# A change to a kernel

A Trainium2 kernel in Tile. Each change is traced through the code before it is run; then its result is given, and at the end why.

## The inputs

From the reference program:

~~~python
kernel_name = 'mk_gps_d2_gnn_r16_9b443a'
~~~

The reference program's inputs, by name, type and shape:

~~~text
x: float32 [625, 1024]
src: int32 [10000]
dst: int32 [10000]
L0_gnn_rms_w: float32 [1024]
L0_gnn_W_down: float32 [1024, 256]
L0_gnn_Wl: float32 [256, 256]
L0_gnn_Wr: float32 [256, 256]
L0_gnn_att: float32 [4, 64]
L0_gnn_W_up: float32 [256, 1024]
L0_mix_W_q: float32 [1024, 1024]
L0_mix_b_q: float32 [1024]
L0_mix_W_k: float32 [1024, 1024]
L0_mix_b_k: float32 [1024]
L0_mix_W_v: float32 [1024, 1024]
L0_mix_b_v: float32 [1024]
L0_mix_W_o: float32 [1024, 1024]
L0_mix_b_o: float32 [1024]
L0_ffn_w_gate: float32 [256, 1024]
L0_ffn_w_up: float32 [256, 1024]
L0_ffn_w_down: float32 [1024, 256]
L1_gnn_W_self0: float32 [1024, 1024]
L1_gnn_W_neigh0: float32 [1024, 1024]
L1_gnn_b0: float32 [1024]
L1_gnn_W_self1: float32 [1024, 1024]
L1_gnn_W_neigh1: float32 [1024, 1024]
L1_gnn_b1: float32 [1024]
L1_mix_Wq: float32 [1024, 1024]
L1_mix_bq: float32 [1024]
L1_mix_Wk: float32 [1024, 1024]
L1_mix_bk: float32 [1024]
L1_mix_Wv: float32 [1024, 1024]
L1_mix_bv: float32 [1024]
L1_mix_Wo: float32 [1024, 1024]
L1_mix_bo: float32 [1024]
L1_ffn_g1: float32 [1024]
L1_ffn_g2: float32 [1024]
L1_ffn_Wq: float32 [1024, 1024]
L1_ffn_Wkc: float32 [256, 1024]
L1_ffn_Wvc: float32 [256, 1024]
L1_ffn_Wo: float32 [1024, 1024]
L1_ffn_Wr: float32 [8, 1024]
L1_ffn_expert_bias: float32 [8]
L1_ffn_sW1: float32 [1024, 1024]
L1_ffn_sW2: float32 [1024, 1024]
L1_ffn_sW3: float32 [1024, 1024]
L1_ffn_eW1: float32 [8, 1024, 1024]
L1_ffn_eW2: float32 [8, 1024, 1024]
L1_ffn_eW3: float32 [8, 1024, 1024]
~~~

## The kernel

This version passes the check below. Parts that the changes do not touch are left out, as marked.

~~~python
from contextlib import ExitStack
import concourse.bass as bass
import concourse.tile as tile
from concourse import mybir
from concourse.masks import make_identity
from concourse._compat import with_exitstack
# ... lines 7 to 12 stand in the diff
AX = mybir.AxisListType
PSUM = bass.MemoryType.PSUM
DRAM = bass.MemoryType.DRAM
N = 625
NT = 5
P = 125
NP = 626
HN = 313
E = 10000
ET = E // P
EN = -(-E // 128)
EF = E // 128
ER = E - EF * 128
D = 1024
KC = D // 128
# ... lines 28 to 40 left out
def attempt(ctx: ExitStack, tc: tile.TileContext, w: dict, out: bass.AP, shifted: bool):
    nc = tc.nc
    const = ctx.enter_context(tc.tile_pool(name="const", bufs=1))
    dram = ctx.enter_context(tc.tile_pool(name="dram", bufs=1, space=DRAM))
    psums = []
    def ps1(name):
        pool, n = psums[-1]
        return pool.tile([128, 512], FP, tag="ps1", name=name, bufs=n)
    def ps2(name):
        return psums[-1][0].tile([128, 2, 512], FP, tag="ps2", name=name, bufs=3)
    ident = const.tile([128, 128], FP, name="ident")
    make_identity(nc, ident)
# ... lines 53 to 56 left out
    ones = const.tile([128, 128], FP, name="ones")
    nc.vector.memset(ones, 1.0)
# ... lines 59 to 62 left out
    inside = const.tile([128, 2], FP, name="inside")
    nc.vector.memset(inside, 1.0)
    def test(col, src, n, pool):
        p, f = src.shape
        lo = pool.tile([128, n], FP, tag="lo", name="lo", bufs=1)[0:p, 0:f]
        hi = pool.tile([128, n], FP, tag="hi", name="hi", bufs=1)[0:p, 0:f]
        nc.vector.tensor_scalar(lo, src, LEAST, None, op0=ALU.is_ge)
        nc.vector.tensor_scalar(hi, src, MOST, None, op0=ALU.is_le)
        nc.vector.tensor_tensor(lo, lo, hi, op=ALU.mult)
        nc.vector.tensor_reduce(inside[0:p, col:col + 1], lo, AX.X, ALU.min)
    turn = [0]
    def copy(dst, src):
        turn[0] ^= 1
        if turn[0]:
            nc.vector.tensor_copy(dst, src)
        else:
            nc.scalar.activation(dst, src, AF.Copy)
    def rows(pool, src, lo, n, tag, bufs=2):
        t = pool.tile([128, n], FP, tag=tag, name=tag, bufs=bufs)
        nc.sync.dma_start(out=t, in_=src[:, lo:lo + n].to_broadcast([128, n]))
        return t
    class Half:
        def __init__(self, pool, src, c, tag="w", padded=None):
            v = src.rearrange("(k p) n -> p k n", p=128)
            self.parts = []
            for i in range(2):
                t = pool.tile([128, 4, 512], FP, tag=tag, name="w", padded_shape=padded)
                nc.sync.dma_start(out=t, in_=v[:, 4 * i:4 * i + 4, c * 512:(c + 1) * 512])
                self.parts.append(t)
        def __call__(self, k, lo=0, n=512):
            return self.parts[k // 4][:, k % 4, lo:lo + n]
    def group(dst, pairs):
        for i, (lhsT, rhs) in enumerate(pairs):
            nc.tensor.matmul(dst, lhsT=lhsT, rhs=rhs, start=(i == 0), stop=(i == len(pairs) - 1))
    def feat(name, pairs):
        p = ps2(name)
        for h in range(2):
            group(p[:, h, :HN], [(a, b[:, h * HN:(h + 1) * HN]) for a, b in pairs])
        return p[:, :, :HN]
    def halves(ap):
        return ap.rearrange("p (h n) -> p h n", h=2)
    def nodes(t):
        return slice(t * P, (t + 1) * P)
    def pad(T):
        nc.vector.memset(T[:, :, N:NP], 0.0)
    def transpose_in(T, t, src, finish=None):
        for h in range(2):
            p = ps1("ptr").rearrange("p (c n) -> p c n", c=4)
            for c in range(4):
                k = 4 * h + c
                nc.tensor.transpose(p[:, c, :P], src[:, k * 128:(k + 1) * 128], ident[:P, :P])
            dst = T[:, 4 * h:4 * h + 4, nodes(t)]
            if finish is None:
                copy(dst, p[:, :, :P])
            else:
                finish(dst, p[:, :, :P], h)
    def rows_dma(eng, dst, src):
        eng.dma_start(out=dst[0:112], in_=src[0:112])
# ... lines 121 to 127 stand in the diff
            self.open = []
        def __call__(self, prep=None, pe=None, after=None, after2=None):
            if prep is not None:
                prep()
            for steps in self.open:
                if steps:
                    steps.pop(0)()
            self.open = [steps for steps in self.open if steps]
            if pe is not None:
                pe()
            self.open.append([f for f in (after, after2) if f is not None])
# ... lines 139 to 142 left out
    wpool = graph.enter_context(tc.tile_pool(name="w", bufs=6))
    big = graph.enter_context(tc.tile_pool(name="big", bufs=2))
    midp = graph.enter_context(tc.tile_pool(name="mid", bufs=4))
    mixed_up = graph.enter_context(ExitStack())
    mix = mixed_up.enter_context(tc.tile_pool(name="mix", bufs=1))
    hand = graph.enter_context(ExitStack())
    hand.enter_context(tc.manual_schedule(engines={
# ... lines 150 to 152 left out
    hold = {}
    def mid(shape, name):
        return midp.tile(shape, FP, tag="mid", name=name)
    def bigT(name):
        return big.tile([128, KC, NP], FP, tag="big", name=name, padded_shape=[128, KC, 640])
    class LinearAttention:
        def __init__(self, xnT, names, bq, work, rows_on):
            self.xnT, self.names, self.work, self.rows_on = xnT, names, work, rows_on
            self.bq = mix.tile([128, KC], FP, tag="bq", name="bq", bufs=2)
            rows_on.dma_start(out=self.bq, in_=bq)
            self.kv = []
        def bias(self, src, c, tag):
            t = mix.tile([128, 512], FP, tag=tag, name=tag, bufs=1)
            self.rows_on.dma_start(out=t, in_=src[:, c * 512:(c + 1) * 512].to_broadcast([128, 512]))
            return t
        def half(self, c):
            Wk, bk, Wv, bv = (w[n] for n in self.names[1:])
            self.wk, self.wv = Half(wpool, Wk, c), Half(wpool, Wv, c)
            self.bk, self.bv = self.bias(bk, c, "bk_t"), self.bias(bv, c, "bv_t")
            self.kf = mid([P, NT, 512], "kf")
            self.v = mid([P, NT, 4, 129], "v")
            nc.gpsimd.memset(self.v[:, :, :, 128:129], 1.0)
            self.kv.append(mix.tile([128, 4, 256], FP, tag="kv", name="kv", bufs=2))
        def key(self, t):
            kf, bk, wk = self.kf, self.bk, self.wk
            def pe():
                hold["pk", t] = ps1("pk")
                group(hold["pk", t][:P], [(self.xnT[:, k, nodes(t)], wk(k)) for k in range(KC)])
            def after():
                kb = mix.tile([P, 512], FP, tag="kb", name="kb", bufs=1)
                nc.vector.tensor_tensor(kb, hold.pop(("pk", t))[:P], bk[:P], op=ALU.add)
                ke = mix.tile([P, 512], FP, tag="ke", name="ke", bufs=1)
                nc.scalar.activation(ke, kb, AF.Exp)
                nc.scalar.activation(kb, kb, AF.Relu)
                hold["k", t] = ke, kb
            def after2():
                ke, kb = hold.pop(("k", t))
                nc.vector.scalar_tensor_tensor(kf[:, t, :], ke, 1.0, kb, op0=ALU.min, op1=ALU.add)
            do(None, pe, after, after2)
            self.work(6.9)
        def value(self, t):
            v, bv, wv = self.v, self.bv, self.wv
            def pe():
                hold["pv", t] = ps1("pv")
                group(hold["pv", t][:P], [(self.xnT[:, k, nodes(t)], wv(k)) for k in range(KC)])
            def after():
                nc.vector.tensor_tensor(v[:, t, :, 0:128],
                                        hold.pop(("pv", t))[:P].rearrange("p (a b) -> p a b", a=4),
                                        bv[:P].rearrange("p (a b) -> p a b", a=4), op=ALU.add)
            do(None, pe, after)
            self.work(6.9)
        def states(self):
            kf, v, kv = self.kf, self.v, self.kv[-1]
            def state(a):
                def pe():
                    hold["pkv", a] = ps1("pkv")
                    group(hold["pkv", a][:, :129], [(kf[:, t, a * 128:(a + 1) * 128], v[:, t, a, :])
                                                    for t in range(NT)])
                def after():
                    pkv = hold.pop(("pkv", a))
                    nc.vector.tensor_tensor(kv[:, a, 0:128], pkv[:, 0:128], blockmask, op=ALU.mult)
                    ks = mix.tile([128, 1], FP, tag="ks", name="ks", bufs=2)
                    nc.vector.tensor_copy(ks, pkv[:, 128:129])
                    nc.vector.tensor_scalar(kv[:, a, 128:256], blockmask, ks, None, op0=ALU.mult)
# ... lines 217 to 219 left out
        def query(self, m):
            if m % 4 == 0:
                self.wq = Half(wpool, w[self.names[0]], m // 4)
            wq = self.wq
            def pe():
                hold["pq"] = feat("pq", [(wq(k, m % 4 * 128, 128), self.xnT[:, k, :]) for k in range(KC)])
            def after():
                pq = hold["pq"]
                qe = mix.tile([128, NP], FP, tag="qe", name="qe", bufs=1)
                nc.scalar.activation(halves(qe), pq, AF.Exp, bias=self.bq[:, m:m + 1])
                qf = mix.tile([128, NP], FP, tag="qf", name="qf", bufs=2)
                nc.scalar.activation(halves(qf), pq, AF.Relu, bias=self.bq[:, m:m + 1])
                nc.vector.scalar_tensor_tensor(qf, qe, 1.0, qf, op0=ALU.min, op1=ALU.add)
                hold["qf", m] = qf
            do(None, pe, after)
            self.work(8.5)
        def answer(self, m, oT):
            kv, a = self.kv[m // 4], m % 4
            def pe():
                hold["pdo"] = [feat("pd", [(kv[:, a, 128:256], hold["qf", m])]),
                               feat("po", [(kv[:, a, 0:128], hold["qf", m])])]
            def after():
                pd, po = hold["pdo"]
                z = mix.tile([128, NP], FP, tag="qe", name="z", bufs=1)
                nc.vector.tensor_scalar(halves(z), pd, 1e-6, None, op0=ALU.add)
                nc.vector.reciprocal(z, z)
                nc.vector.tensor_tensor(halves(oT[:, m, :]), po, halves(z), op=ALU.mult)
            do(None, pe, after)
            self.work(3.5)
    with ExitStack() as st0:
        main = st0.enter_context(tc.tile_pool(name="l0", bufs=1))
        goT = main.tile([128, 2, N], FP, name="goT")
        xl1 = main.tile([P, NT, 4, 65], FP, name="xl1")
        table = dram.tile([128 * 3080, 4], FP, name="table")
        tview = table[0:N * N, :].rearrange("(u p d) h -> p u (d h)", u=NT, p=P)
        xnT = bigT("xnT")
        with ExitStack() as edges:
            pool = edges.enter_context(tc.tile_pool(name="l0e", bufs=1))
            psA = edges.enter_context(ExitStack())
            psums.append((psA.enter_context(tc.tile_pool(name="psA", bufs=1, space=PSUM)), 3))
            xin = big.tile([P, NT, D], FP, tag="big", name="xin")
# ... lines 261 to 263 left out
            for dst, name in ((si, "src"), (di, "dst")):
# ... lines 265 to 270 left out
            wd = wpool.tile([128, KC, 256], FP, tag="w", name="wd")
# ... lines 272 to 274 left out
            wlr = wpool.tile([128, 2, 512], FP, tag="w", name="wlr")
# ... lines 276 to 278 left out
            nc.scalar.dma_start(out=att, in_=w["att"].to_broadcast([128, 256]))
            places = pool.tile([128, NP], HF, name="places")
            nc.gpsimd.iota(places, pattern=[[1, NP]], base=0, channel_multiplier=0,
                           allow_small_or_imprecise_dtypes=True)
            none = pool.tile([128, 440], FP, name="none")
            nc.gpsimd.memset(none, FAR if shifted else 0.0)
# ... lines 285 to 289 left out
            def edge_numbers():
                for dst, src in ((sf, si), (df, di)):
                    nc.vector.memset(dst[:, EF:EN], -1.0)
                    nc.vector.tensor_copy(dst[:, 0:EF], src[:, 0:EF])
                    nc.vector.tensor_copy(dst[0:ER, EF:EN], src[0:ER, EF:EN])
                nc.vector.tensor_scalar(up, df, float(HN), None, op0=ALU.is_ge)
                nc.vector.scalar_tensor_tensor(dm, up, -float(HN), df, op0=ALU.mult, op1=ALU.add)
                nc.vector.tensor_scalar(up, up, 4095.0, 1.0, op0=ALU.mult, op1=ALU.add)
                row, col = (df, sf) if shifted else (sf, df)
                nc.vector.scalar_tensor_tensor(at, row, float(N), col, op0=ALU.mult, op1=ALU.add)
# ... lines 300 to 304 left out
            def one_hot():
                t = part["done"] + len(made_ahead)
                slot = ring[:, t % 10, :]
                od, os = slot[:, 0:HN + 1], slot[:, HN + 1:HN + 1 + NP]
                nc.vector.tensor_scalar(od, places[:, 0:HN + 1], dm[:, t:t + 1], up[:, t:t + 1],
                                        op0=ALU.is_equal, op1=ALU.mult)
                nc.vector.tensor_scalar(os, places, sf[:, t:t + 1], None, op0=ALU.is_equal)
                made_ahead.append((od, os))
            def count():
# ... lines 314 to 320 left out
                    hold["hot"] = made_ahead.pop(0)
                    part["done"] += 1
                def pe():
                    od, os = hold["hot"]
                    if t == lo:
                        part["pc"] = psums[-1][0].tile([128, NT, 512], FP, tag="pct", name="pct", bufs=1)
                    for j in range(NT):
                        nc.tensor.matmul(part["pc"][:P, j, :HN], lhsT=os[:, nodes(j)],
                                         rhs=od[:, :HN], start=(t == lo), stop=(t == hi - 1))
                def decode():
                    for j in range(0, NT, 2):
# ... lines 332 to 350 stand in the diff
            xlr = mid([P, NT, 512], "xlr")
            xl_d = dram.tile([N, 256], FP, name="xl_d")
            xr_d = dram.tile([N, 256], FP, name="xr_d")
            mv = pool.tile([P, NT, 2], FP, name="mv")
            rstd = pool.tile([P, NT], FP, name="rstd")
            r0 = pool.tile([P, NT], FP, name="r0")
            def norm(t):
                st = pool.tile([P, 2, 6], FP, tag="st", name="st", bufs=2)
                for h in range(2):
                    nc.vector.bn_stats(st[:, h, :], xin[:, t, h * 512:(h + 1) * 512])
# ... lines 361 to 364 left out
                nc.vector.tensor_scalar(xin[:, t, :], xin[:, t, :], mv[:, t, 0:1], rs,
                                        op0=ALU.subtract, op1=ALU.mult)
# ... lines 367 to 373 left out
            def down(t):
                def pe():
                    pd = hold["pd", t] = ps1("pxd").rearrange("p (c n) -> p c n", c=4)
                    for c in range(2):
                        group(pd[:, c, :P], [(wd[:, k, c * 128:(c + 1) * 128], xnT[:, k, nodes(t)])
                                             for k in range(KC)])
                def after():
                    hold["xdT", t] = pool.tile([128, 2, P], FP, tag="xdT", name="xdT", bufs=2)
                    nc.vector.tensor_copy(hold["xdT", t], hold.pop(("pd", t))[:, 0:2, :P])
                do(None, pe, after)
            def left_right(t):
                def pe():
                    hold["pl", t] = ps1("plr")
                    xdT = hold.pop(("xdT", t))
                    group(hold["pl", t][:P], [(xdT[:, k, :], wlr[:, k, :]) for k in range(2)])
                def after():
                    nc.scalar.activation(xlr[:, t, :], hold.pop(("pl", t))[:P], AF.Identity, scale=r0[:, t:t + 1])
                    rows_dma(nc.scalar, xl_d.rearrange("(t p) e -> t p e", p=P)[t], xlr[:, t, 0:256])
                    rows_dma(nc.gpsimd, xr_d.rearrange("(t p) e -> t p e", p=P)[t], xlr[:, t, 256:512])
# ... lines 393 to 398 left out
            nc.vector.tensor_tensor(wd[:, 4:KC, :], wd[:, 4:KC, :],
                                    rw[:, 4:KC].unsqueeze(2).to_broadcast([128, 4, 256]), op=ALU.mult)
# ... lines 401 to 416 left out
            ring = big.tile([128, 10, 940], BF, tag="big", name="ring", padded_shape=[128, 10, 1024])
# ... lines 418 to 420 left out
            nc.sync.dma_start(out=table.rearrange("(p a b) h -> p a (b h)", p=128, a=28),
                              in_=none.unsqueeze(1).to_broadcast([128, 28, 440]))
            def score(dst, m, n, p):
                nc.vector.scalar_tensor_tensor(m, m, 0.2, m, op0=ALU.mult, op1=ALU.max)
                nc.vector.tensor_tensor(m, m, att[0:p].unsqueeze(1).to_broadcast([p, n, 256]), op=ALU.mult)
                nc.vector.tensor_reduce(dst, m.rearrange("p t (h e) -> p t h e", h=4), AX.X, ALU.add)
                if not shifted:
# ... lines 428 to 433 left out
            def gather(g, j):
# ... lines 435 to 437 left out
                if j < n:
                    for dst, src, ix in ((ab[g][0], xl_d, si), (ab[g][1], xr_d, di)):
                        nc.gpsimd.indirect_dma_start(
                            out=dst[0:p, j, :], out_offset=None, in_=src[:, :],
# ... lines 442 to 455 left out
            own = pool.tile([P, NT, 4], FP, name="own")
            diagonal = table[0:N * (N + 1), :].rearrange("(s d) h -> s d h", d=N + 1)[:, 0, :]
            def self_loops(t):
                m = pool.tile([P, 1, 256], FP, tag="xd", name="gs", bufs=1)
                nc.vector.tensor_tensor(m[:, 0, :], xlr[:, t, 0:256], xlr[:, t, 256:512], op=ALU.add)
                score(own[:, t:t + 1, :], m, 1, P)
                nc.vector.tensor_copy(xl1[:, t, :, 0:64], xlr[:, t, 0:256].rearrange("p (h e) -> p h e", h=4))
                rows_dma(nc.scalar, diagonal[nodes(t), :], own[:, t, :])
# ... lines 464 to 480 left out
            for c in range(2):
# ... lines 482 to 490 left out
                states.append(lin.states())
# ... lines 492 to 498 left out
            psB = ctx.enter_context(tc.tile_pool(name="psB", bufs=1, space=PSUM, reuse_waits="tile"))
            psums.append((psB, 2))
            oT = bigT("oT")
            wo, raw = [], []
# ... lines 503 to 521 left out
        xpool = ctx.enter_context(tc.tile_pool(name="xpool", bufs=1, side="right", reuse_waits="tile"))
        x = xpool.tile([P, NT, D], FP, name="x")
        late = st0.enter_context(tc.tile_pool(name="l0r", bufs=1, reuse_waits="tile"))
# ... lines 525 to 537 left out
            def after():
                nc.vector.tensor_scalar(wmean, hold["pm"][:, 0:3], 1.0 / (256 * D), 1e-5, op0=ALU.mult, op1=ALU.max)
                nc.vector.reciprocal(wscale, wmean)
# ... lines 541 to 554 left out
                        nc.tensor.matmul(hold["px", t][:P, c, :], lhsT=oT[:, k, nodes(t)], rhs=wo[c](k),
                                         start=(k == 0), stop=False)
# ... lines 557 to 572 left out
                sc = mix.tile([P, NP], FP, tag="qe", name="sc", bufs=1)[:, 0:N].unsqueeze(2)
# ... lines 574 to 592 left out
            def after():
                pg4 = hold["pg"]
                nc.vector.tensor_scalar(dens[:, t, :], pg4[:P, :, 64], 1e-16 if shifted else 1e-30, None, op0=ALU.add)
                den = late.tile([P, 4], FP, tag="den", name="den", bufs=2)
                nc.vector.reciprocal(den, dens[:, t, :])
                go = hold["go"] = late.tile([P, 4, 64], FP, tag="go", name="go", bufs=1)
                nc.vector.tensor_tensor(go, pg4[:P, :, 0:64],
                                        den.unsqueeze(2).to_broadcast([P, 4, 64]), op=ALU.mult)
# ... lines 601 to 607 left out
            def after():
                nc.scalar.activation(goT[:, :, nodes(t)], hold["pt"][:, 0:2, :P], AF.Copy)
            do(None, pe, after)
        def up_again(t):
            px = hold.pop(("px", t))
            def pe():
                for c in range(2):
                    for k in range(2):
                        nc.tensor.matmul(px[:P, c, :], lhsT=goT[:, k, nodes(t)],
                                         rhs=wu[:, k, c * 512:(c + 1) * 512], start=False, stop=(k == 1))
            def after():
                nc.vector.tensor_tensor(x[:, t, :].rearrange("p (c n) -> p c n", c=2), px[:P],
                                        x[:, t, :].rearrange("p (c n) -> p c n", c=2), op=ALU.add)
# ... lines 621 to 623 left out
        mv1 = mix.tile([P, NT, 2], FP, name="mv1")
        rs1 = mix.tile([P, NT], FP, name="rs1")
# ... lines 626 to 634 left out
        def quantise(dst, src, r):
            nc.vector.tensor_reduce(r, src, AX.X, ALU.max, apply_absolute_value=True)
# ... lines 637 to 639 left out
            nc.vector.tensor_scalar(dst, src, sx, MAGIC, op0=ALU.mult, op1=ALU.add)
        def ffn(t):
            room = late.tile([128, 1536], FP, tag="room", name="room", bufs=1)
            xq = room[:P, 0:D]
            qT = room[:, D:D + KC * 64].bitcast(BF).rearrange("p (k n) -> p k n", k=KC)
            sg = room[:P, 0:256]
            hT = room[:, 256:384].bitcast(BF).rearrange("p (k n) -> p k n", k=2)
            def p1():
                stats(t, mv0, rs0)
                nc.vector.tensor_scalar(xq, x[:, t, :], mv0[:, t, 0:1], rs0[:, t:t + 1],
                                        op0=ALU.subtract, op1=ALU.mult)
                quantise(xq, xq, rx[:, t:t + 1])
            def f1():
                def pe():
                    for h in range(2):
                        p = ps1("ptr").rearrange("p (c n) -> p c n", c=4)
                        for c in range(4):
                            k = 4 * h + c
                            nc.tensor.transpose(p[:, c, :P], xq[:, k * 128:(k + 1) * 128], ident[:P, :P])
                        nc.vector.tensor_scalar(qT[:, 4 * h:4 * h + 4, 0:P], p[:, :, :P], MAGIC, None,
                                                op0=ALU.subtract)
                do(None, pe)
            def f2():
                def pe():
                    hold["pgu"] = ps1("pgu")
                    group(hold["pgu"][:P], [(qT[:, k, 0:P], gu[:, k, :]) for k in range(KC)])
                def after():
                    pgu = hold["pgu"]
                    rgu = late.tile([P, 2], FP, tag="rgu", name="rgu", bufs=2)
                    nc.vector.tensor_scalar(rgu, wmean[:P, 0:2], rx[:, t:t + 1], None, op0=ALU.mult)
                    nc.vector.tensor_scalar(rgu[:, 0:1], rgu[:, 0:1], 0.5, None, op0=ALU.mult)
                    nc.scalar.activation(sg, pgu[:P, 0:256], AF.Tanh, scale=rgu[:, 0:1])
                    nc.vector.scalar_tensor_tensor(sg, sg, 1.0, pgu[:P, 0:256], op0=ALU.add, op1=ALU.mult)
                    nc.vector.tensor_tensor(rgu[:, 1:2], rgu[:, 0:1], rgu[:, 1:2], op=ALU.mult)
                    nc.vector.scalar_tensor_tensor(sg, pgu[:P, 256:512], rgu[:, 1:2], sg, op0=ALU.mult, op1=ALU.mult)
                    quantise(sg, sg, rh[:, t:t + 1])
                do(None, pe, after)
            def f3():
                def pe():
                    hold["ph"] = ps1("phT").rearrange("p (c n) -> p c n", c=4)
                    for c in range(2):
                        nc.tensor.transpose(hold["ph"][:, c, :P], sg[:, c * 128:(c + 1) * 128], ident[:P, :P])
                def after():
                    nc.vector.tensor_scalar(hT[:, :, 0:P], hold["ph"][:, 0:2, :P], MAGIC, None, op0=ALU.subtract)
                do(None, pe, after)
            def f4():
                def pe():
                    hold["pdn"] = [ps1("pdn") for c in range(2)]
                    for c in range(2):
                        group(hold["pdn"][c][:P], [(hT[:, k, 0:P], dn[:, k, c * 512:(c + 1) * 512])
                                                   for k in range(2)])
                def after():
                    rd = late.tile([P, 1], FP, tag="rd", name="rd", bufs=2)
                    nc.vector.tensor_scalar(rd, wmean[:P, 2:3], rh[:, t:t + 1], None, op0=ALU.mult)
                    for c in range(2):
                        xc = x[:, t, c * 512:(c + 1) * 512]
                        nc.vector.scalar_tensor_tensor(xc, hold["pdn"][c][:P], rd, xc, op0=ALU.mult, op1=ALU.add)
                do(None, pe, after)
            def p5():
                stats(t, mv1, rs1)
                nc.vector.tensor_scalar(xq, x[:, t, :], mv1[:, t, 0:1], rs1[:, t:t + 1],
                                        op0=ALU.subtract, op1=ALU.mult)
# ... lines 702 to 730 left out
        for p in range(NT + 2):
# ... lines 732 to 744 left out
            if p == 0:
                xnT1 = bigT("xnT1")
                nc.gpsimd.memset(xnT1[:, :, N:NP], 0.0)
# ... lines 748 to 751 left out
            for t in range(2 * p, min(2 * p + 2, NT)):
                for c in range(2):
                    xc = x[:, t, c * 512:(c + 1) * 512]
                    nc.vector.tensor_tensor(xc, xc, bo[c][:P], op=ALU.add)
# ... lines 756 to 762 left out
                spacer(p, 1)
            if p < NT:
                turn_sums(p)
            if 1 <= p <= NT:
                made_of[p - 1][3]()
            do()
            if p < NT:
                up_again(p)
            if 1 <= p <= NT:
                made_of[p - 1][4]()
        for f, t in kv_pieces:
# ... lines 774 to 793 stand in the diff
    for f in states[0]:
        f()
    lin1.value(0)
    degrees()
# ... lines 798 to 805 stand in the diff
        f()
    xnh = []
    for m in range(KC):
        if m + 1 < KC:
# ... lines 810 to 820 stand in the diff
        for t in range(NT):
            nc.gpsimd.tensor_tensor(x[:, t, :], x[:, t, :], b_t[:P], op=ALU.add)
    meanT = []
    for k in range(KC):
# ... lines 825 to 834 stand in the diff
        if m % 4 == 0:
            ws, wn = Half(wpool, w["W_self0"], m // 4), Half(wpool, w["W_neigh0"], m // 4)
            hT.append(mid([128, 4, NP], "hT"))
        a = m % 4
        def pe():
            hold["ph"] = feat("ph", [(ws(k, a * 128, 128), xnT1[:, k, :]) for k in range(KC)]
                              + [(wn(k, a * 128, 128), meanT[k // 4][:, k % 4, :]) for k in range(KC)])
# ... lines 842 to 863 stand in the diff
        g = g_t[:, which, 4 * h:4 * h + 4].unsqueeze(2).to_broadcast([128, 4, n])
        nc.vector.tensor_tensor(dst, src, g, op=ALU.mult)
    g_t = few.tile([128, 2, KC], FP, name="g_t")
    nc.gpsimd.dma_start(out=g_t[:, 0, :], in_=w["g1"])
    nc.gpsimd.dma_start(out=g_t[:, 1, :], in_=w["g2"])
    zero = pool.tile([128, 256], FP, name="zero")
    nc.gpsimd.memset(zero, 0.0)
    for k in range(4):
        nc.gpsimd.dma_start(out=rows_d[N:N + 1, k * 256:(k + 1) * 256], in_=zero[0:1, :])
    for b in range(NB_MIN, NB):
        nc.gpsimd.dma_start(out=y_d[b * 128:(b + 1) * 128, :].rearrange("p (a n) -> p a n", a=4),
                            in_=zero.unsqueeze(1).to_broadcast([128, 4, 256]))
    nxT = pool.tile([128, KC, NP], FP, name="nxT")
    nc.gpsimd.memset(nxT[:, :, N:NP], 0.0)
    mv2 = few.tile([P, NT, 2], FP, name="mv2")
    rs2 = few.tile([P, NT], FP, name="rs2")
    r1 = few.tile([P, NT], FP, name="r1")
    r2 = few.tile([P, NT], FP, name="r2")
    def norm_rows(t):
# ... lines 883 to 887 left out
        nc.scalar.activation(rs, mv2[:, t, 1:2], AF.Sqrt, bias=eps_ln[:P], scale=1.0)
        nc.vector.reciprocal(rs, rs)
        nc.vector.scalar_tensor_tensor(rr, mv2[:, t, 1:2], rs, rs, op0=ALU.mult, op1=ALU.mult)
        nc.scalar.activation(rr, rr, AF.Sqrt, bias=eps_6[:P], scale=1.0)
        nc.vector.reciprocal(rr, rr)
        nc.vector.tensor_tensor(rr, rr, rs, op=ALU.mult)
        xs = hold["xs", t] = pool.tile([P, D], FP, tag="xs", name="xs", bufs=2)
        nc.vector.tensor_scalar(xs, x[:, t, :], mv2[:, t, 0:1], rr, op0=ALU.subtract, op1=ALU.mult)
    def turn_rows(T, t, which):
        xs = hold.pop(("xs", t))
# ... lines 898 to 918 stand in the diff
    wkc = wpool.tile([128, KC, 256], FP, tag="w", name="wkc")
    nc.sync.dma_start(out=wkc, in_=w["Wkc"].rearrange("(k p) n -> p k n", p=128))
    wvc = wpool.tile([128, KC, 256], FP, tag="w", name="wvc")
    nc.sync.dma_start(out=wvc, in_=w["Wvc"].rearrange("(k p) n -> p k n", p=128))
    wq = [Half(wpool, w["Wq"], c) for c in range(2)]
    def value(t):
        def pe():
            hold["pv"] = ps1("pvc")
            group(hold["pv"][:P, :256], [(nxT[:, k, nodes(t)], wvc[:, k, :]) for k in range(KC)])
        do(None, pe, lambda: copy(vc[:, t, :], hold["pv"][:P, :256]))
    def in_halves(name, pairs, dst):
        def piece(h):
            def pe():
                if h == 0:
                    hold[name] = ps2(name)
                group(hold[name][:, h, :HN], [(a, b[:, h * HN:(h + 1) * HN]) for a, b in pairs])
            do(None, pe, (lambda: copy(halves(dst), hold[name][:, :, :HN])) if h else None)
        return piece
    def query(head, a):
        dst = qT[head % 2][:, a, :]
        return in_halves(f"pq{a}", [(wq[head // 2](k, (2 * (head % 2) + a) * 128, 128), nxT[:, k, :])
                                    for k in range(KC)], dst)
    qT = []
    for i in range(2):
        qT.append(mid([128, 2, NP], "qT"))
    keys = [in_halves(f"pkc{a}", [(wkc[:, k, a * 128:(a + 1) * 128], nxT[:, k, :]) for k in range(KC)],
                      kcT[:, a, :]) for a in range(2)]
    q0 = [query(0, a) for a in range(2)]
    keys[0](0)
    norm_rows(NT - 1)
    keys[1](0)
    q0[0](0)
    turn_rows(nxT, NT - 1, 0)
    for t in range(3):
        value(t)
    keys[0](1)
    keys[1](1)
    do()
    nc.vector.tensor_copy(kcT[:, :, N:NP], kcT[:, :, 0:1])
    q0[0](1)
    q0[1](0)
    q0[1](1)
# ... lines 961 to 963 left out
    pT = big.tile([128, NT, D], FP, tag="big", name="pT")[:P, :, 0:NP]
    nc.gpsimd.memset(pT[:, :, N:NP], 0.0)
    def score(head, t):
        q = qT[head % 2]
        def pe():
            psc = hold["psc", t] = ps2("psc")
            for h in range(2):
                group(psc[:P, h, :HN], [(q[:, a, nodes(t)], kcT[:, a, h * HN:(h + 1) * HN]) for a in range(2)])
        def after():
            psc = hold.pop(("psc", t))[:P, :, :HN]
            mx = pool.tile([P, 1], FP, tag="mx", name="mx", bufs=2)
            nc.vector.tensor_reduce(mx, psc, AX.XY, ALU.max)
            nc.vector.tensor_scalar(mx, mx, -1.0 / 16.0, None, op0=ALU.mult)
            pr = pool.tile([P, NP], FP, tag="pr", name="pr", bufs=3)
            den = pool.tile([P, 1], FP, tag="den", name="den", bufs=3)
            nc.scalar.activation(halves(pr), psc, AF.Exp, bias=mx, scale=1.0 / 16.0, accum_out=den)
            hold["pr", t] = pr, den
        def after2():
            pr, den = hold["pr", t]
            nc.vector.tensor_tensor(den, den, pr[:, N:NP], op=ALU.subtract)
# ... lines 984 to 986 left out
    def turn_scores(t):
        def pe():
            pr, _ = hold.pop(("pr", t))
            pp = hold["pp"] = [ps1("ppT").rearrange("p (c n) -> p c n", c=4) for i in range(2)]
            for s in range(NT):
                nc.tensor.transpose(pp[s // 4][:P, s % 4, :P], pr[:, nodes(s)], ident[:P, :P])
        def after():
            pp = hold["pp"]
            nc.vector.tensor_copy(pT[:, 0:4, nodes(t)], pp[0][:P, :, :P])
            nc.scalar.activation(pT[:, 4, nodes(t)], pp[1][:P, 0, :P], AF.Copy)
        do(None, pe, after)
    def attend(head, a):
        def pe():
            hold["po", a] = feat("po", [(vc[:, s, a * 128:(a + 1) * 128], pT[:, s, :]) for s in range(NT)])
        do(None, pe, lambda: copy(halves(aT[:, 2 * head + a, :]), hold["po", a]))
# ... lines 1002 to 1020 left out
    wo = [Half(wpool, w["Wo"], c) for c in range(2)]
# ... lines 1022 to 1024 left out
    pool = ctx.enter_context(tc.tile_pool(name="exp", bufs=1, reuse_waits="tile"))
    tT = bigT("tT")
    nc.gpsimd.memset(tT[:, :, N:NP], 0.0)
# ... lines 1028 to 1030 left out
    def project(t):
        def prep():
            xs = hold["X", t] = pool.tile([128, D], FP, tag="yb", name="X", bufs=2)[:P]
            nc.vector.tensor_scalar(xs, x[:, t, :], mv2[:, t, 0:1], rs2[:, t:t + 1],
                                    op0=ALU.subtract, op1=ALU.mult)
        def pe():
            hold["pX", t] = ps2("pX2")
            for c in range(2):
                group(hold["pX", t][:P, c, :], [(aT[:, k, nodes(t)], wo[c](k)) for k in range(KC)])
        def after():
            X, pX = hold["X", t], hold.pop(("pX", t))
            Xv = X.rearrange("p (c n) -> p c n", c=2)
            nc.vector.tensor_tensor(Xv, pX[:P], Xv, op=ALU.add)
            xs = hold["xs", t] = pool.tile([128, D], FP, tag="xg", name="xs", bufs=2)[:P]
            rr = r2[:, t:t + 1]
            nc.scalar.activation(xs, X, AF.Square, accum_out=rr)
            nc.scalar.activation(rr, rr, AF.Sqrt, bias=eps_6[:P], scale=1.0 / D)
            nc.vector.reciprocal(rr, rr)
            nc.vector.tensor_scalar(xs, X, rr, None, op0=ALU.mult)
            rows_dma(nc.scalar, rows_d[nodes(t), :], xs)
            nc.gpsimd.tensor_tensor(x[:, t, :], x[:, t, :], X, op=ALU.add)
# ... lines 1052 to 1054 left out
    turn_rows(tT, 0, 1)
    for t in range(2, NT):
        project(t)
        turn_rows(tT, t - 1, 1)
    hT = bigT("hT")
    sw13 = [None, None]
    def hidden_halves(m):
        if m % 4 == 0:
            sw13[:] = [Half(wpool, w["sW1"], m // 4), Half(wpool, w["sW3"], m // 4)]
        w1, w3 = sw13
        def piece(h):
            def pe():
                if h == 0:
                    hold["p13"] = [ps2("p1"), ps2("p3")]
                for p, wt in zip(hold["p13"], (w1, w3)):
                    group(p[:, h, :HN], [(wt(k, m % 4 * 128, 128), tT[:, k, h * HN:(h + 1) * HN])
                                         for k in range(KC)])
            def after():
                p1_, p3_ = hold["p13"]
                sg = pool.tile([128, 2, HN], FP, tag="su", name="sg", bufs=2)
                nc.scalar.activation(sg, p1_[:, :, :HN], AF.Sigmoid)
                nc.vector.tensor_tensor(sg, p1_[:, :, :HN], sg, op=ALU.mult)
                nc.vector.tensor_tensor(halves(hT[:, m, :]), p3_[:, :, :HN], sg, op=ALU.mult)
# ... lines 1078 to 1085 left out
    turn_rows(tT, NT - 1, 1)
    h0(1)
    eb_t = pool.tile([P, NE], FP, name="eb_t")
    nc.gpsimd.dma_start(out=eb_t, in_=w["expert_bias"].to_broadcast([P, NE]))
    lg = pool.tile([P, NT, NE], FP, name="lg")
    lgT = pool.tile([NE, NP], FP, name="lgT")
    def logits():
        hold["plT"] = ps2("plgT")
        for h in range(2):
            group(hold["plT"][:NE, h, :HN], [(wr[:, k, :], tT[:, k, h * HN:(h + 1) * HN]) for k in range(KC)])
    def turn_logits():
        pl = hold["pl"] = ps1("plg")
        for t in range(NT):
            nc.tensor.transpose(pl[:P, t * NE:(t + 1) * NE], lgT[:, nodes(t)], ident[:NE, :NE])
# ... lines 1100 to 1102 left out
    before = pool.tile([P, P], FP, name="before")
# ... lines 1104 to 1184 left out
    nc.vector.tensor_tensor(rank, rank, first_blk.unsqueeze(1).to_broadcast([P, NT, NE]), op=ALU.add)
# ... lines 1186 to 1255 left out
        py = ps2("pyb")
# ... lines 1257 to 1261 left out
    sw2 = [big.tile([128, 5, D], FP, tag="big", name="sw2"), gpool.tile([128, 3, D], FP, tag="CT", name="sw2b")]
# ... lines 1263 to 1282 left out
    with tc.manual_schedule(engines={mybir.EngineType.PE, mybir.EngineType.DVE, mybir.EngineType.Pool}):
# ... lines 1284 to 1291 left out
        def shared(t):
            for c in range(2):
# ... lines 1294 to 1296 left out
                xc = x[:, t, c * 512:(c + 1) * 512]
# ... lines 1298 to 1388 left out
~~~

## The check

Each version is built for the chip and then run in the instruction-level simulator with its race detector on. The run must end, and the outputs must be finite and agree with the reference within bounds. A version can fail by a data race, a semaphore race, a deadlock, NaN or inf, wrong values, a read of memory that it has not written, or a refusal by the build. The simulator fills memory that was never written with NaN and refuses most reads of bytes that still belong to an earlier tile. Tile gives a tile its slot at its first write; tiles of one tag take their slots in the order in which the code first writes them, while other ready work may be reordered; a deadlock over slots is found when the kernel is built. The race detector takes semaphore waits and drains, with what follows from them, as order. Queue order serves between TensorE's matmuls and transposes, except in the row-tile case below; on another engine it does not order a compute instruction's write after an earlier compute instruction's read, whatever the distance. It also counts as data races, when nothing orders them, two engines on one PSUM bank and 32-partition quadrant, reads included; two matmuls from different row tiles of one tiling mode into one bank and quadrant; and two Pool instructions in which different Q7 cores both read or both write the same 16 partitions, the cores being counted from each operand's start partition. A wait on an engine's compute instruction covers its earlier compute instructions. Most reads of SBUF or PSUM bytes last written under another tensor's name are refused, padding included.

## Change 1, to the kernel above

~~~diff
--- before.py
+++ after.py
@@ -7,6 +7,7 @@
 FP = mybir.dt.float32
 BF = mybir.dt.bfloat16
 HF = mybir.dt.float16
+FR = mybir.dt.float32r
 I32 = mybir.dt.int32
 AF = mybir.ActivationFunctionType
 ALU = mybir.AluOpType
@@ -121,7 +122,8 @@
         eng.dma_start(out=dst[112:P], in_=src[112:P])
     graph = ctx.enter_context(ExitStack())
     gpool = graph.enter_context(tc.tile_pool(name="graph", bufs=1))
-    CT = gpool.tile([P, NT, NP], FP, tag="CT", name="CT")
+    CTr = gpool.tile([P, NT, NP], FP if shifted else FR, tag="CT", name="CT")
+    CT = CTr if shifted else CTr.bitcast(FP)
     xrows = w["x"].rearrange("(t p) d -> t p d", p=P)
     class Stream:
         def __init__(self):
@@ -332,19 +334,20 @@
                         js = slice(j, min(j + 2, NT))
                         n = js.stop - j
                         low, high, v = CT[:, js, 0:HN], CT[:, js, HN:NP], part["pc"][:P, js, :HN]
+                        low_r, high_r = CTr[:, js, 0:HN], CTr[:, js, HN:NP]
                         u = pool.tile([P, 2, HN], FP, tag="u", name="u", bufs=1)[:, 0:n, :]
                         nc.vector.tensor_scalar(u, v, 1728.0, BIG, op0=ALU.subtract, op1=ALU.add)
                         nc.vector.tensor_scalar(u, u, BIG, None, op0=ALU.subtract)
                         if lo == 0:
-                            nc.vector.tensor_tensor(low, v, u, op=ALU.subtract)
-                            nc.vector.tensor_scalar(high, u, 1.0 / 4096, None, op0=ALU.mult)
+                            nc.vector.tensor_tensor(low_r, v, u, op=ALU.subtract)
+                            nc.vector.tensor_scalar(high_r, u, 1.0 / 4096, None, op0=ALU.mult)
                         else:
-                            nc.vector.scalar_tensor_tensor(high, u, 1.0 / 4096, high, op0=ALU.mult, op1=ALU.add)
+                            nc.vector.scalar_tensor_tensor(high_r, u, 1.0 / 4096, high, op0=ALU.mult, op1=ALU.add)
                             nc.vector.tensor_tensor(u, v, u, op=ALU.subtract)
-                            nc.vector.tensor_tensor(low, low, u, op=ALU.add)
+                            nc.vector.tensor_tensor(low_r, low, u, op=ALU.add)
                     if hi == EN:
                         for s in range(NT):
-                            nc.vector.tensor_tensor(CT[:, s, nodes(s)], CT[:, s, nodes(s)], ident[:P, :P],
+                            nc.vector.tensor_tensor(CTr[:, s, nodes(s)], CT[:, s, nodes(s)], ident[:P, :P],
                                                     op=ALU.add)
                 do(prep, pe, decode if t == hi - 1 else None)
                 return True
@@ -774,20 +777,36 @@
             getattr(lin1, f)(t)
         test(0, dens.rearrange("p t h -> p (t h)"), 4 * NT, late)
         do.flush()
-    dinv = mix.tile([P, NP], FP, tag="qe", name="dinv", bufs=1)
+    few = ctx.enter_context(tc.tile_pool(name="few", bufs=1, side="right", reuse_waits="tile"))
+    sage = mixed_up.enter_context(tc.tile_pool(name="sage", bufs=1, reuse_waits="tile"))
+    dinv = sage.tile([128, NP], FP, name="dinv")
+    dinvT = few.tile([P, NT], FP, name="dinvT")
     b0_t = mix.tile([128, KC], FP, tag="bq", name="b0_t", bufs=2)
     nc.gpsimd.dma_start(out=b0_t, in_=w["b0"])
     def degrees():
         for t in range(NT):
-            nc.vector.tensor_tensor(CT[:, t, nodes(t)], CT[:, t, nodes(t)], ident[:P, :P], op=ALU.subtract)
+            nc.vector.tensor_tensor(CTr[:, t, nodes(t)], CT[:, t, nodes(t)], ident[:P, :P], op=ALU.subtract)
         def pe():
             pdeg = hold["pdeg"] = ps2("pdeg")
             for h in range(2):
-                group(pdeg[:P, h, :HN], [(ones[:P, :P], CT[:, s, h * HN:(h + 1) * HN]) for s in range(NT)])
+                group(pdeg[:, h, :HN], [(ones[:P, :], CT[:, s, h * HN:(h + 1) * HN]) for s in range(NT)])
         def after():
-            nc.vector.tensor_scalar(halves(dinv), hold["pdeg"][:P, :, :HN], 1.0, None, op0=ALU.max)
+            nc.vector.tensor_scalar(halves(dinv), hold["pdeg"][:, :, :HN], 1.0, None, op0=ALU.max)
+            if not shifted:
+                most = sage.tile([128, 1], FP, name="most")
+                nc.vector.tensor_reduce(most, dinv, AX.X, ALU.max)
+                nc.vector.tensor_scalar(inside[:, 1:2], most, 4095.0, None, op0=ALU.is_le)
             nc.vector.reciprocal(dinv, dinv)
+            own = mix.tile([P, NP], FP, tag="qe", name="own", bufs=1)[:, 0:N].rearrange("p (t n) -> p t n", t=NT)
+            nc.vector.tensor_tensor(own, dinv[:P, 0:N].rearrange("p (t n) -> p t n", t=NT),
+                                    ident[:P, :P].unsqueeze(1).to_broadcast([P, NT, P]), op=ALU.mult)
+            nc.vector.tensor_reduce(dinvT, own, AX.X, ALU.add)
         do(None, pe, after)
+    def split(src, high, low):
+        nc.scalar.activation(high, src, AF.Copy)
+        if not shifted:
+            nc.vector.tensor_tensor(low, src, high.bitcast(FP), op=ALU.subtract)
+    NUM = FP if shifted else FR
     states = [lin1.states()]
     lin1.half(1)
     lin1.key(0)
@@ -798,8 +817,6 @@
     for t in range(1, NT):
         lin1.key(t)
         lin1.value(t)
-        nc.vector.tensor_tensor(CT[:, t, :], CT[:, t, :], dinv, op=ALU.mult)
-    nc.vector.tensor_tensor(CT[:, 0, :], CT[:, 0, :], dinv, op=ALU.mult)
     oT = bigT("oT1")
     lin1.query(0)
     for f in lin1.states():
@@ -810,11 +827,15 @@
             lin1.query(m + 1)
         lin1.answer(m, oT)
         if m < 2:
-            xh = mid([P, NT, 512], "xnh")
+            parts = [midp.tile([P, NT, 512], NUM, tag="mid", name="xnh")]
+            parts.append(sage.tile([P, NT, 512], NUM, name="xnl") if m else
+                         midp.tile([P, NT, 512], NUM, tag="mid", name="xnl"))
             for t in range(NT):
-                nc.vector.tensor_scalar(xh[:, t, :], x[:, t, m * 512:(m + 1) * 512], mv1[:, t, 0:1],
+                xh = mix.tile([P, 512], FP, tag=("kb", "ke")[t % 2], name="xh", bufs=1)
+                nc.vector.tensor_scalar(xh, x[:, t, m * 512:(m + 1) * 512], mv1[:, t, 0:1],
                                         rs1[:, t:t + 1], op0=ALU.subtract, op1=ALU.mult)
-            xnh.append(xh)
+                split(xh, parts[0][:, t, :], parts[1][:, t, :])
+            xnh.append(parts[0:1] if shifted else parts)
     for name in ("b1", "L1_bo"):
         b_t = mix.tile([128, D], FP, tag="kv", name="b_t", bufs=2)
         nc.gpsimd.dma_start(out=b_t, in_=w[name].to_broadcast([128, D]))
@@ -825,10 +846,16 @@
         if k % 4 == 0:
             meanT.append(mid([128, 4, NP], "meanT"))
         def pe():
-            hold["pa"] = feat("pa", [(xnh[k // 4][:, s, k % 4 * 128:k % 4 * 128 + 128], CT[:, s, :])
-                                     for s in range(NT)])
+            p = hold["pa"] = ps2("pa")
+            for h in range(2):
+                group(p[:, h, 0:HN + 1], [(xp[:, s, k % 4 * 128:k % 4 * 128 + 128],
+                                           CTr[:, s, h * (HN - 1):h * (HN - 1) + HN + 1])
+                                          for xp in xnh[k // 4] for s in range(NT)])
         def after(k=k):
-            copy(halves(meanT[k // 4][:, k % 4, :]), hold["pa"])
+            m = meanT[k // 4][:, k % 4, :]
+            for h in range(2):
+                nc.vector.tensor_tensor(m[:, h * HN:(h + 1) * HN], hold["pa"][:, h, h:h + HN],
+                                        dinv[:, h * HN:(h + 1) * HN], op=ALU.mult)
         do(None, pe, after)
     hT = []
     for m in range(KC):
@@ -842,22 +869,24 @@
         def after(m=m):
             nc.scalar.activation(halves(hT[m // 4][:, m % 4, :]), hold["ph"], AF.Relu, bias=b0_t[:, m:m + 1])
         do(None, pe, after)
-    z = big.tile([P, NT, D], FP, tag="big", name="z")
-    for c in range(2):
+    z, ws, wo = [], [], []
+    def neighbours(c):
+        zc = big.tile([P, 2, NT, 512], NUM, tag="big", name="z")
+        z.append(zc)
         wn1 = Half(wpool, w["W_neigh1"], c)
+        ws.append(Half(wpool, w["W_self1"], c))
+        wo.append(Half(wpool, w["L1_Wo"], c))
         for t in range(NT):
             def pe():
                 hold["pz"] = ps1("pz")
                 group(hold["pz"][:P], [(hT[k // 4][:, k % 4, nodes(t)], wn1(k)) for k in range(KC)])
-            def after(t=t, c=c):
-                copy(z[:, t, c * 512:(c + 1) * 512], hold["pz"][:P])
+            def after(t=t):
+                split(hold["pz"][:P], zc[:, 0, t, :], zc[:, 1, t, :])
             do(None, pe, after)
-    ws = [Half(wpool, w["W_self1"], c) for c in range(2)]
-    wo = [Half(wpool, w["L1_Wo"], 0), Half(midp, w["L1_Wo"], 1, tag="mid", padded=[128, 4, 645])]
+    neighbours(0)
     mixed_up.close()
     rows_d = dram.tile([N + 1, D], FP, name="rows_d")
     y_d = dram.tile([128 * NB, D], FP, name="y_d")
-    few = ctx.enter_context(tc.tile_pool(name="few", bufs=1, reuse_waits="tile"))
     attn = ctx.enter_context(ExitStack())
     pool = attn.enter_context(tc.tile_pool(name="attn", bufs=1, reuse_waits="tile"))
     def by_gain(dst, src, which, h, n):
@@ -898,21 +927,26 @@
         do(None, lambda: transpose_in(T, t, xs, lambda dst, src, h: by_gain(dst, src, which, h, P)))
     def last_of(t, c):
         def pe():
-            hold["px"] = ps1("px3")
-            group(hold["px"][:P], [(hT[k // 4][:, k % 4, nodes(t)], ws[c](k)) for k in range(KC)]
-                  + [(oT[:, k, nodes(t)], wo[c](k)) for k in range(KC)]
-                  + [(CT[:, s, nodes(t)], z[:, s, c * 512:(c + 1) * 512]) for s in range(NT)])
+            p = hold["px"] = ps2("px3")
+            group(p[:P, 0, :], [(hT[k // 4][:, k % 4, nodes(t)], ws[c](k)) for k in range(KC)]
+                  + [(oT[:, k, nodes(t)], wo[c](k)) for k in range(KC)])
+            group(p[:P, 1, :], [(CTr[:, s, nodes(t)], z[c][:, i, s, :]) for i in range(1 if shifted else 2)
+                                for s in range(NT)])
         def after():
             xc = x[:, t, c * 512:(c + 1) * 512]
-            nc.vector.tensor_tensor(xc, hold["px"][:P], xc, op=ALU.add)
+            nc.vector.tensor_tensor(xc, hold["px"][:P, 0, :], xc, op=ALU.add)
+            nc.vector.scalar_tensor_tensor(xc, hold["px"][:P, 1, :], dinvT[:, t:t + 1], xc,
+                                           op0=ALU.mult, op1=ALU.add)
         do(None, pe, after)
     for t in range(NT):
         last_of(t, 0)
+    neighbours(1)
+    for t in range(NT):
+        last_of(t, 1)
         if t:
             norm_rows(t - 1)
-        last_of(t, 1)
-        if t:
-            turn_rows(nxT, t - 1, 0)
+        if t > 1:
+            turn_rows(nxT, t - 2, 0)
     kvc = mid([128, 2 * NP + NT * 256], "kvc")
     kcT = kvc[:, 0:2 * NP].rearrange("p (a n) -> p a n", a=2)
     vc = kvc[:P, 2 * NP:].rearrange("p (t e) -> p t e", t=NT)
~~~

### Trace

1. The hunks in diff order.
 - Imports: adds `FR`, float32r.
 - gpool: `CTr` is FR unless shifted, and `CT` is its FP view. Tag "CT", [125,5,626].
 - `decode` and the identity add: writes go through `CTr`, reads through `CT`.
 - `few` opens earlier on the right side. The new pool `sage` holds `dinv` [128,626] and `most`; `few` gains `dinvT` [125,5]. `degrees` writes 128 partitions, `inside[:, 1:2]`, `own` (tag "qe") and `dinvT`. `split` and `NUM` are new.
 - The two `CT * dinv` scalings are removed.
 - `xnh` becomes high and low parts: three "mid" tiles, one "sage" tile, and "kb"/"ke" scratch.
 - `meanT`: an FR matmul over 314 columns, then a product with `dinv`.
 - `neighbours(c)`: `z` in "big" [125,2,5,512], with six "w" tiles per call.
 - `last_of`: `ps2`, two banks, `dinvT` scaling. Loops: c=0 for all t, `neighbours(1)`, then c=1 with `norm_rows(t - 1)` and `turn_rows(nxT, t - 2, 0)`.

2. Writes of `CTr`. `low_r` covers columns 0:313 and `high_r` covers 313:626, for js 0:2, 2:4 and 4:5. Every column of all five blocks is therefore written before a read. Both names are views of one tile, so the written-name rule is met. The printed later writers (identity add and subtract) also go through `CTr`. The operands are VectorE elementwise ones, with the PSUM source `v` as the only PSUM input.

3. `degrees`. `ones[:P, :]` has 128 columns, so `pdeg` has 128 written partitions and `halves(dinv)` reads exactly those. `own` covers columns 0:625 = 5×125, the product with `ident` leaves the diagonal, and the sum gives dinvT[p,t] = dinv[125t+p]. Could `dinv` in `sage` die too early? Its last reader is the `after` of `meanT` k=7, popped by the first `do` of the hT loop, ahead of `mixed_up.close()`. That closes it. An unseen user of `inside` column 1 cannot be judged.

4. Removed scaling. Mean column n was sum xn·CT[s,n]·dinv[n], and dinv[n] is now applied after the sum. In `last_of`, output row n of block t is multiplied by `dinvT[:, t:t + 1]`, the same factor. The algebra matches.

5. `meanT` indices. h=0: columns 0:314, read back at 0:313. h=1: start 312, stop 626, read back at 1:314, which is column 313..625. Each half fits 512 fp32, one bank. Both matmul operands are FR. The Trainium skill gives no parity rule for float32r, so neither 314 moving columns nor, in `last_of`, 125 stationary ones can be faulted here.

6. "mid" slots, four of them. After the second `states`, kf and v are free. m=0 takes two, m=1 takes one, meanT[0] takes the fourth. meanT[1] is first written by the `after` of k=4, after the matmuls k=0..3 that last read the m=0 parts. hT[0] and hT[1] then find the m=0 low and m=1 high slots free. No cycle.

7. "big" slots, two of them. z[0] is 2·5·512·4 = 20480 bytes, equal to 8·640·4. It takes `xnT1`'s slot after hT m=7. oT stays live to `last_of(4, 1)`. z[1] needs z[0]'s slot, released by the matmul of `last_of(4, 0)`, which precedes `neighbours(1)` on TensorE. Would z[1] be forced onto oT's slot? Slots come from a free pool, so only z[0]'s slot is a candidate. No deadlock.

8. "w" slots, six. `neighbours(0)` fills wn1, ws[0] and wo[0]. In `neighbours(1)`, wn1 reuses the slots freed by the first wn1, while ws[1] and wo[1] wait for `last_of(4, 0)`, which needs none of them. No cycle.

9. `split` on PSUM: ScalarE reads `hold["pz"]`, VectorE reads the same bank and also `high`, which ScalarE wrote. The read of `high` forces a wait on the activation, so the two bank reads are ordered. "kb"/"ke" scratch alternates by t%2 and is released after both readers.

10. Space with `sage` open: CT 12520, w 49152, big 40960, mid 4·10320 = 41280, mix about 24100, x 20480, sage about 12750, few and const about 2000. The sum is near 203250 against about 212,800. Unseen constants remain, with over 9 KB spare at this point.

11. The last loop, by hand. Before: `if t: turn_rows(nxT, t - 1, 0)` gave blocks 0, 1, 2, 3 for t=1..4. After: `if t > 1: turn_rows(nxT, t - 2, 0)` gives
 - t=0: nothing; t=1: `norm_rows(0)`;
 - t=2: `norm_rows(1)`, block 0 turned;
 - t=3: `norm_rows(2)`, block 1 turned;
 - t=4: `norm_rows(3)`, block 2 turned.
 Is block 3 turned later? The printed tail has `norm_rows(NT - 1)` and `turn_rows(nxT, NT - 1, 0)`, which is block 4. The diff adds nothing between the loop and `kvc`, and the code from `wkc` on is printed up to `q0[1](1)` with no call for block 3.

12. Could omitted lines 961 to 963 turn it? `turn_rows` does `hold.pop(("xs", t))`. In the passing code block 3 was already popped at t=4, so a second call there would fail on the missing key; besides, those lines follow the reads below. The later `turn_rows(tT, t - 1, 1)` writes tT, after `project` has set a new `hold["xs", 3]`. So nothing writes nxT columns 375:500; the only other printed write is the memset of `N:NP`.

13. Who reads them? `keys[0](0)` reads columns 0:313 only, blocks 0 to 2, all written. `keys[0](1)` runs `group` with `b[:, 313:626]` of `nxT[:, k, :]`, which includes 375:500. `keys[1](1)` and both `q0` second halves do the same. The read is certain on every schedule.

14. What do the bytes hold? `nxT` is in pool `attn`, opened after `mixed_up.close()` released `mix` and `sage`. It takes 8·626·4 = 20032 bytes of space that by the stack order lies over those pools, whose tiles were written. The bytes still belong to earlier tiles, or in places were never written. The simulator refuses the first kind.

15. Weighing: slots, banks, indices and `dinv` scaling close. The float32r operand rules stay open but show no fault. The missing transpose of block 3 is certain, and is met at `keys[0](1)`, before any output. The forecast is a refused read of nxT columns that this tile never wrote, ahead of NaN or wrong values.

Verdict before the run: it reads memory that it has not written, or goes out of bounds (chance of passing: 3 in 100).

### Result

The version read memory that it had not written, or went out of bounds.

~~~text
RuntimeError: Attempt to read data for sbuf tensor nxT_4813 (id: 416) accessed memory that's potentially conflicting with
  - bv_t_3690 (line 167, id: 326)
~~~

## Trying a fix

Steps 11 to 13 found it: block 3 of `nxT_4813` (id 416) is never turned. Step 14's earlier-tile bytes are those of `bv_t_3690` (line 167, id 326), a `mix` tile. One `turn_rows(nxT, NT - 2, 0)` ahead of `keys[0](1)` is missing.

~~~diff
--- before.py
+++ after.py
@@ -980,4 +980,5 @@
     q0 = [query(0, a) for a in range(2)]
     keys[0](0)
+    turn_rows(nxT, NT - 2, 0)
     norm_rows(NT - 1)
     keys[1](0)
~~~

`norm_rows(3)` has run at t=4, so `hold["xs", 3]` exists and is popped once. `keys[0](0)` needs only blocks 0 to 2; every second half follows the new call. The two `xs` slots suffice, since `xs` 2 is turned before `norm_rows(NT - 1)`, and `transpose_in` takes `ps1` slots, not the three of `ps2`. No space is added. The remaining risk is a later fault that the refusal hid, such as float32r rounding in the values. Chance of passing: 87 in 100.

The patched version passed the check.

The run confirms that turning block 3 before the full-width reads is enough, and that no further fault in the check lay behind the refusal; the patched version was not run on a chip. The patch cures the fault, since it supplies the missing data. It gives up no part of the change: `t - 2` stays in the loop. The same call right after the loop, ahead of `keys[0](0)`, would also supply the block, but no run tested that place.

## Why change 1 failed

The rule that decides is the check's own: the simulator refuses most reads of bytes that still belong to an earlier tile. Before the change, `turn_rows(nxT, t - 1, 0)` under `if t:` reached block 3 at t = 4, and the tail supplied block 4, so every block was written before a second half read it. On a chip (not run) the code shows harm too: keys and queries of 125 nodes would be computed from leftover bytes.

The trace in hindsight. Step 11 decided it, and steps 12 and 13 hold with it; step 14 named `mix`, the pool of `bv_t_3690`, among the pools under `nxT`. Step 10 rested partly on estimated constants, and step 12 argued around left-out lines from the key that is popped. The failing run got past the build, so no space refusal, operand refusal or slot deadlock arose. The patched version passed with the float32r operands unchanged, which settles the doubt of step 5 for the build and for the simulator's bounds, on the inputs that the check runs.

To carry over. When a software-pipelined loop is given a longer lag, such as `t - 1` becoming `t - 2`, list the indices handled by the loop and by the code after it, and check that each index left over is still handled before the first read that covers its bytes.
